# A change to a kernel

A Trainium2 kernel in raw Bass. Each change is traced through the code before it is run; then its result is given, and at the end why.

## The inputs

The reference program's inputs, by name, type and shape:

~~~text
x: float32 [3125, 256]
src: int32 [100000]
dst: int32 [100000]
edge_attr_128: float32 [100000, 128]
edge_weight: float32 [100000]
edge_weight_n2: float32 [100000]
L0_gnn_W1: float32 [256, 256]
L0_gnn_W2: float32 [256, 256]
L1_gnn_Wn: float32 [256, 256]
L1_gnn_bn: float32 [256]
L1_gnn_We: float32 [256, 128]
L1_gnn_be: float32 [256]
L1_gnn_attn: float32 [1, 1, 256]
L2_gnn_gamma: float32 [256]
L2_gnn_beta: float32 [256]
L2_gnn_W_in: float32 [256, 256]
L2_gnn_b_in: float32 [256]
L2_gnn_W_out: float32 [256, 256]
L2_gnn_b_out: float32 [256]
L2_gnn_W_x2i: float32 [512, 512]
L2_gnn_b_x2i: float32 [512]
L2_gnn_W_h2h: float32 [256, 512]
L3_gnn_W_conv: float32 [256, 128]
L3_gnn_b_conv: float32 [128]
L3_gnn_W_lin: float32 [128, 64]
L3_gnn_b_lin: float32 [64]
L3_gnn_W_dec1: float32 [64, 128]
L3_gnn_b_dec1: float32 [128]
L3_gnn_W_dec2: float32 [128, 256]
L3_gnn_b_dec2: float32 [256]
~~~

## The kernel

This version passes the check below. Parts that the changes do not touch are left out, as marked.

~~~python
import concourse.bass as bass
from concourse import mybir
from contextlib import ExitStack
fp32 = mybir.dt.float32
bf16 = mybir.dt.bfloat16
i32 = mybir.dt.int32
ALU = mybir.AluOpType
ACT = mybir.ActivationFunctionType
AX = mybir.AxisListType
ds = bass.ds
N = 3125
E = 100000
D = 256
DE = 128
P = 125
NB = N // P
EC = E // P
L = 128
BUCKETS = NB * NB
G = 8
RING = 4
PARTS = 4
W = G // PARTS
# ... lines 24 to 35 left out
EPS = 1e-5
EVEN = (slice(0, 112), slice(112, P))
class Steps:
    def __init__(self, sems, unroll, amount=1, i0=0, head=0):
        self.sems, self.unroll, self.amount, self.i0, self.head = sems, unroll, amount, i0, head
    def begin(self, eng):
        if self.i0 == 0:
            for sem in self.sems:
                eng.sem_inc(sem, self.head)
# ... lines 45 to 47 left out
                pool.dma_start(k["spare"][k["spare_rows"]:k["spare_rows"] + 1, :], k["ones"][0:1, :]).then_inc(sem, self.head)
# ... lines 49 to 51 left out
    def sem(self, j):
        return self.sems[j % len(self.sems)]
# ... lines 54 to 56 left out
    def after(self, eng, i, j):
        eng.wait_ge(self.sem(j), (self._count(i, j) + 1) * self.amount + self.head)
    def freed(self, eng, i, j):
        eng.wait_ge(self.sem(j), self._count(i, j) * self.amount + self.head)
class Chain:
    def __init__(self, eng, sem, start=0):
        self.eng, self.sem, self.start, self.n = eng, sem, start, 0
    def __call__(self, ins):
        self.n += 1
        ins.then_inc(self.sem, 1)
        self.eng.wait_ge(self.sem, self.start + self.n)
class Scope:
    def __init__(self, nc, ctx, tag):
        self.nc, self.ctx, self.tag = nc, ctx, tag
        self.sems = []
        self.regs = {}
    def sb(self, name, shape, dt=fp32):
        return self.ctx.enter_context(self.nc.sbuf_tensor(f"{self.tag}_{name}", shape, dt))
    def ps(self, name, shape, dt=fp32):
        return self.ctx.enter_context(self.nc.psum_tensor(f"{self.tag}_{name}", shape, dt))
    def sem(self, name):
        self.sems.append(self.ctx.enter_context(self.nc.semaphore(f"{self.tag}_{name}")))
        return self.sems[-1]
# ... lines 80 to 85 left out
def clear_semaphores(nc, scope):
    with nc.Block() as block:
        @block.gpsimd
        def _(pool):
            for sem in scope.sems:
                pool.sem_clear(sem)
def load_rows(sp, rows, sem):
    for tile, vector in rows:
        sp.dma_start(tile[:, :], vector.partition_broadcast(P)).then_inc(sem, 16)
# ... lines 95 to 105 left out
    def __init__(self, eng, s, name, table, most):
        self.eng, self.table, self.most = eng, table, most
        self.regs = s.registers(eng, name)
    def load(self, g):
        self.eng.load(self.regs, self.table[0:1, ds(G * g, G)])
    def some(self, a, b):
        return [self.eng.snap(r, min_val=0, max_val=self.most) for r in self.regs[a:b]]
def zero_tiles(nc, k, ps, a=0, b=7):
# ... lines 114 to 117 left out
    def __init__(self, s, parts):
        self.parts = parts
        self.buf = s.sb("ring", [L, RING, len(parts), G * P], bf16)
        self.landed = [s.sem(f"landed{r}") for r in range(RING)]
        self.arrived = s.sem("arrived")
    def on_sp(self, sp, k, read):
        hot = k["hot"]
        def load(g, j):
            for n, part in enumerate(self.parts):
                sp.dma_start(self.buf[:, j % RING, n, :], hot[ds(g, 1), :, part, :].rearrange("o p n -> (o p) n")
                             ).then_inc(self.landed[j % RING], 16)
# ... lines 129 to 152 left out
    ctx = ExitStack()
# ... lines 154 to 174 left out
        raw_in, rest_in, consts, filled, stored, padded = (
            a.sem(n) for n in ("raw_in", "rest_in", "consts", "filled", "stored", "padded"))
        chain_sem, pool_chain = a.sem("chain"), a.sem("pool_chain")
        split, moded, rowed, turned, blocks_out, fields_out = (
            a.sem(n) for n in ("split", "moded", "rowed", "turned", "blocks_out", "fields_out"))
        hot, counted, m5ed, summed, grouped, prefixed, mined, flipped, spread, vdone = (
            a.sem(n) for n in ("hot", "counted", "m5ed", "summed", "grouped", "prefixed", "mined", "flipped", "spread", "vdone"))
# ... lines 182 to 273 left out
                            ins = v.tensor_scalar(attnb[:, t, :], k["ones"][:, :], attnc[:, t:t + 1], None, ALU.mult)
# ... lines 275 to 304 left out
            def _(act):
                for t, (rows, plane) in enumerate(((dbr, dblkg), (sbr, sblkg))):
                    act.wait_ge(split, t + 1)
                    nc.scalar.copy(rows[:, :].rearrange("g (j p) -> g j p", j=C), by_node(plane)).then_inc(rowed, 1)
                for t, field in ((2, DST), (3, SRC), (4, WIN), (5, WOUT)):
                    act.wait_ge(turned, t + 1)
                    s = 8 * (t % 2)
                    nc.scalar.copy(stage[:, :, field].rearrange("p (g j) -> p g j", j=C),
                                   pT[0:P, s:s + 8, 0:GP].rearrange("p j g -> p g j")).then_inc(fields_out, 1)
# ... lines 314 to 356 left out
def phase_front(nc, k, edge_attr, A, X):
    ctx = ExitStack()
    with ctx:
# ... lines 360 to 383 left out
        ps = b.ps("ps", [128, 4096])
# ... lines 385 to 389 left out
        based, cols_hot, rows_hot, multiplied, dotted, picked, placed = (
            b.sem(n) for n in ("based", "cols_hot", "rows_hot", "multiplied", "dotted", "picked", "placed"))
# ... lines 392 to 395 left out
        rooted, firsts, listed, rowed, packed, needed, tabled, list_chain, tallied, shifted = (
            b.sem(n) for n in ("rooted", "firsts", "listed", "rowed", "packed", "needed", "tabled", "list_chain", "tallied", "shifted"))
        hots, used, moved, passed = (b.sem(n) for n in ("hots", "used", "moved", "passed"))
        fetched = [b.sem(f"fetched{r}") for r in range(RING)]
        saved = [b.sem(f"saved{r}") for r in range(RING)]
        stored = [b.sem(f"stored{r}") for r in range(2)]
# ... lines 402 to 405 left out
        with nc.Block() as block:
# ... lines 407 to 521 left out
                chain(v.tensor_copy(eye[:, :], k["ident"][0:NB, 0:NB]))
                chain(v.tensor_scalar(minus[:, :], k["ident"][0:NB, 0:NB], -1.0, None, ALU.mult))
# ... lines 524 to 647 left out
            def _(pe):
                t_ = nc.tensor
                def carry(i, u):
# ... lines 651 to 653 left out
                    for t in range(2):
                        part = theirs[0:NB, 1 - h, C, P + NB * t:P + NB * t + NB]
                        ins = t_.matmul(pC[h], eye[:, :], part.unsqueeze(1).to_broadcast([NB, C + 1, NB]), start=False, stop=False,
                                        skip_group_check=True)
                    ins.then_inc(counted, 1)
                def count(i, u):
# ... lines 660 to 662 left out
                    t_.matmul(pC[h][:, 0:1], k["zeros_bf"][0:P, 0:NB], k["zeros_bf"][0:P, 0:1], start=True, stop=False,
                              skip_group_check=True)
                    for c in range(C):
                        t_.matmul(pC[h][:, NB * (c + 1):NB * (C + 1)], ohd[:, u, c, :],
                                  ohs[:, u, c, :].unsqueeze(1).to_broadcast([P, C - c, NB]), start=False, stop=False,
                                  skip_group_check=True)
                def negate(i, u):
# ... lines 670 to 672 left out
                    t_.matmul(pC[h], minus[:, :], theirs[0:NB, h, :, P:P + NB], start=False, stop=False,
                              skip_group_check=True).then_inc(negated, 1)
# ... lines 675 to 719 left out
                with pe.Fori(0, NB // 5) as i:
                    for j in range(5):
                        d = 5 * i + j
                        g0, g1 = group_range(pe, k, d)
                        with pe.Fori(g0, g1) as g:
                            tiles = at.some(0, G)
                            pe.wait_ge(hots, g + 1)
                            for c in range(G):
# ... lines 728 to 733 left out
                                left, right = (ring[:, ds(g % RING, 1), field, c * P:(c + 1) * P].rearrange("p a n -> p (a n)")
                                               for field in (SRC, DST))
                                ins = t_.matmul(ps[0:P, ds(tiles[c], P)], left, right, start=False, stop=False,
                                                skip_group_check=True)
# ... lines 738 to 763 left out
def phase_lookup(nc, k, tag, part, values, per_turn, finish, prepare=None):
    ctx = ExitStack()
    with ctx:
# ... lines 767 to 771 left out
        turned = s.sb("turned", [P, 2, G * L], bf16)
        pt = s.ps("pt", [128, 2, G * L])
        pz = s.ps("pz", [128, 2, 512])
        z = s.sb("z", [L, 2, 2 * G])
        split, chain_sem = s.sem("split"), s.sem("chain")
        flipped, copied = s.sem("flipped"), s.sem("copied")
        looked = s.steps("looked", 2, 2, head=1)
        finished = s.steps("finished", 2, 2, head=1)
# ... lines 780 to 782 left out
            def _(sp):
                ring.on_sp(sp, k, [flipped])
# ... lines 785 to 834 left out
                chain(v.tensor_copy(ident_bf[:, :], k["ident"][:, :]))
# ... lines 836 to 855 left out
def phase_greatest(nc, k, logit, negated, scratch):
    ctx = ExitStack()
    with ctx:
# ... lines 859 to 864 left out
        ps = s.ps("ps", [128, 4096])
        greatest, diag, ones = s.sb("greatest", [P, NB]), scratch[:, :, 0:P], s.sb("ones", [P, L])
        read, grouped, floored, lowered, joined = (s.sem(n) for n in ("read", "grouped", "floored", "lowered", "joined"))
        passed, turned, ended = (s.sem(n) for n in ("passed", "turned", "ended"))
        def top(d):
            return top8[:, ds(d % 2, 1), :].rearrange("p a n -> p (a n)")
        with nc.Block() as block:
            @block.sync
            def _(sp):
                ring.on_sp(sp, k, [read])
            @block.vector
            def _(dve):
# ... lines 877 to 901 left out
                dve.wait_ge(turned, 1)
                v.tensor_reduce(greatest[:, :], ps[0:P, 0:NB * L].rearrange("p (b l) -> p b l", l=L), AX.X, ALU.max).then_inc(ended, 1)
                dve.wait_ge(ended, 1)
                for b in range(NB):
                    ins = v.tensor_scalar(diag[:, b, :], k["ident"][0:P, 0:P], greatest[:, b:b + 1], -1.0, ALU.mult, ALU.mult)
                ins.then_inc(ended, 1)
                dve.wait_ge(turned, 2)
                v.tensor_copy(negated, ps[:, 0:NB * L].rearrange("p (b l) -> p b l", l=L)[:, :, 0:P]).then_inc(ended, 1)
                dve.wait_ge(ended, 3)
            @block.scalar
            def _(act):
                def lower(d):
                    nc.scalar.copy(top(d), floor[:, :]).then_inc(lowered, 1)
                act.wait_ge(floored, 1)
                for d in range(2):
                    lower(d)
                with act.Fori(2, NB) as d:
                    act.wait_ge(joined, d - 1)
                    lower(d)
            @block.gpsimd
            def _(pool):
                nc.gpsimd.memset(ones[:, :], 1.0)
                nc.gpsimd.memset(floor[:, :], -BIG).then_inc(floored, 1)
            @block.tensor
            def _(pe):
                pe.wait_ge(joined, NB)
                for b in range(NB):
                    ins = nc.tensor.transpose(ps[0:P, L * b:L * b + L], tops[:, b, :], k["ident"][:, :])
                ins.then_inc(turned, 1)
# ... lines 931 to 934 left out
                ins.then_inc(turned, 1)
        clear_semaphores(nc, s)
class Count:
    def __init__(self, scope, name, head=0):
        self.sem, self.head = scope.sem(name), head
    def begin(self, eng):
        eng.sem_inc(self.sem, self.head)
    def after(self, eng, d):
        eng.wait_ge(self.sem, d + 1 + self.head)
    def freed(self, eng, d):
        eng.wait_ge(self.sem, d + 1)
def blocks_of(eng, step):
    step(0, 0, 0)
    with eng.Fori(0, (NB - 1) // 2) as i:
        step(2 * i + 1, 1, i)
        step(2 * i + 2, 0, i + 1)
def row(A, d):
    return A[:, ds(d, 1), :].rearrange("p a n -> p (a n)")
class RowNorm:
    CHAINED = 5
    def __init__(self, s):
        self.stats, self.mv = s.sb("stats", [P, 2, 6]), s.sb("mv", [P, 2, 2])
        self.ve, self.sd, self.rs = s.sb("ve", [P, 2]), s.sb("sd", [P, 2]), s.sb("rs", [P, 2])
        self.shifted, self.rooted = Count(s, "shifted"), Count(s, "rooted")
        self.passed = s.sem("passed")
    def on_dve(self, nc, dve, chain, d, h, r, y):
# ... lines 961 to 965 left out
        dve.sem_inc(self.shifted.sem, 1)
# ... lines 967 to 969 left out
    def on_act(self, nc, act, d, h):
        self.shifted.after(act, d)
        nc.scalar.activation(self.sd[:, h:h + 1], self.ve[:, h:h + 1], ACT.Sqrt).then_inc(self.rooted.sem, 1)
def phase_gemm(nc, k, tag, X, weights, width, rows, chained, epilogue, fetch=None):
    KC = D // 128
    ctx = ExitStack()
    with ctx:
# ... lines 977 to 979 left out
        tiles = {name: s.sb(name, [P, vec.shape[-1]]) for name, vec in rows.items()}
        pt = s.ps("pt", [128, 2, 512])
        po = s.ps("po", [128, 2, 512])
        ready, chain_sem = s.sem("ready"), s.sem("chain")
        fetched = [s.sem(f"fetched{f}") for f in range(5)] if fetch is not None else []
        turned, copied, multiplied, finished = (Count(s, n, 2) for n in ("turned", "copied", "multiplied", "finished"))
        n_ready = 16 * (len(weights) + len(rows))
        with nc.Block() as block:
            @block.sync
            def _(sp):
                for wd, c0, n in weights:
                    sp.dma_start(w[:, :, c0:c0 + n], wd.rearrange("(t c) n -> c t n", c=128)).then_inc(ready, 16)
                load_rows(sp, [(tiles[name], vec) for name, vec in rows.items()], ready)
                for f, sem in enumerate(fetched):
                    for rows_of in EVEN:
                        sp.dma_start(X[rows_of, 5 * f:5 * f + 5, 0:D], fetch[5 * f:5 * f + 5, rows_of, :].rearrange("b p n -> p b n")
                                     ).then_inc(sem, 16)
            @block.scalar
            def _(act):
                copied.begin(act)
                def step(d, h, n):
                    turned.after(act, d)
                    multiplied.freed(act, d)
                    nc.scalar.copy(xt[:, h, :, :], pt[:, h, 0:KC * 128].rearrange("p (t q) -> p t q", q=128)[:, :, 0:P]
                                   ).then_inc(copied.sem, 1)
                blocks_of(act, step)
            @block.tensor
            def _(pe):
                t_ = nc.tensor
                def turn(d, h):
# ... lines 1010 to 1012 left out
                    ins.then_inc(turned.sem, 1)
                def multiply(d, h):
# ... lines 1015 to 1018 left out
                    ins.then_inc(multiplied.sem, 1)
                pe.wait_ge(ready, n_ready)
# ... lines 1021 to 1030 left out
            def _(dve):
                dve.wait_ge(ready, n_ready)
                finished.begin(dve)
                def step(d, h, n):
                    chain = Chain(dve, chain_sem, d * chained)
                    multiplied.after(dve, d)
                    epilogue(dve, chain, d, po[0:P, h, :], tiles)
                    assert chain.n == chained, (tag, chain.n)
                    dve.sem_inc(finished.sem, 1)
                blocks_of(dve, step)
        clear_semaphores(nc, s)
PIECES = 5
PB = NB // PIECES
LOOK = 2 * PIECES
class Linear:
    KC = D // 128
    def __init__(self, nc, s, k, x, rowed, weights, rows, chained, finish):
        self.nc, self.k, self.x, self.rowed, self.weights, self.chained, self.finish = nc, k, x, rowed, weights, chained, finish
# ... lines 1049 to 1051 left out
        self.tiles = {name: tile for name, (tile, _) in self.rows.items()}
        self.pt, self.po = s.ps("pt", [128, 2, 512]), s.ps("pl", [128, 2, 512])
        self.ready, self.chain_sem = s.sem("ready"), s.sem("lchain")
        self.n_ready = 16 * (1 + len(rows))
        self.turned, self.copied, self.multiplied, self.finished = (
            Count(s, n, 2) for n in ("turned", "copied", "multiplied", "finished"))
    def load(self, sp):
        sp.dma_start(self.w[:, :, :], self.weights.rearrange("(t c) n -> c t n", c=128)).then_inc(self.ready, 16)
        load_rows(sp, self.rows.values(), self.ready)
    def pe_begin(self, pe):
        self.turned.begin(pe)
        self.multiplied.begin(pe)
    def pe(self, pe, q, d, h, n):
        t_ = self.nc.tensor
        if q == 1:
# ... lines 1067 to 1070 left out
            ins.then_inc(self.turned.sem, 1)
        if q == 3:
            pe.wait_ge(self.ready, self.n_ready)
# ... lines 1074 to 1077 left out
            ins.then_inc(self.multiplied.sem, 1)
    def act_begin(self, act):
        self.copied.begin(act)
    def act(self, act, d, h, n):
        self.turned.after(act, d)
        self.multiplied.freed(act, d)
        self.nc.scalar.copy(self.xt[:, h, :, :], self.pt[:, h, 0:self.KC * 128].rearrange("p (t q) -> p t q", q=128)[:, :, 0:P]
                            ).then_inc(self.copied.sem, 1)
    def dve_begin(self, dve):
        dve.wait_ge(self.ready, self.n_ready)
        self.finished.begin(dve)
    def dve(self, dve, d, h, n):
        chain = Chain(dve, self.chain_sem, d * self.chained)
        self.multiplied.after(dve, d)
        self.finish(dve, chain, d, self.po[0:P, h, :], self.tiles)
        assert chain.n == self.chained, chain.n
# ... lines 1094 to 1178 stand in the diff
        s = Scope(nc, ctx, tag)
        T = s.sb("T", [L, LOOK, PB * P])
        x = s.sb("x", [P, 2, width])
        tmp = s.sb("tmp", [P, 2, width])
        po = s.ps("po", [128, 2, 512])
        landed = [s.sem(f"landed{f}") for f in range(LOOK)]
        used, chain_sem = s.sem("used"), s.sem("chain")
        rowed = Count(s, "rowed", 2)
        row_of, on_act = make_row(s)
        tail = make_tail(s, x, rowed)
        with nc.Block() as block:
            @block.sync
            def _(sp):
                def piece(d, q):
                    sp.dma_start(T[:, PIECES * (d % 2) + q, :], k["counts"][d, :, q * PB * P:(q + 1) * PB * P]
                                 ).then_inc(landed[PIECES * (d % 2) + q], 16)
# ... lines 1195 to 1199 left out
                for d in range(2, NB):
                    for q in range(PIECES):
                        sp.wait_ge(used, PIECES * (d - 2) + q + 1)
                        piece(d, q)
            @block.tensor
            def _(pe):
                def step(d, h, n):
                    rowed.freed(pe, d)
                    for q in range(PIECES):
                        pe.wait_ge(landed[PIECES * h + q], 16 * n + 16)
# ... lines 1210 to 1213 left out
                        ins.then_inc(used, 1)
# ... lines 1215 to 1221 left out
            def _(act):
                def step(d, h, n):
                    if not isinstance(d, int) or d > 0:
                        tail.act(act, d - 1, 1 - h, n - 1 + h)
                    if on_act:
                        on_act(act, d, h, x, rowed)
                tail.act_begin(act)
                blocks_of(act, step)
                tail.act(act, NB - 1, (NB - 1) % 2, NB // 2)
            @block.vector
            def _(dve):
                def step(d, h, n):
                    if not isinstance(d, int) or d > 0:
                        tail.dve(dve, d - 1, 1 - h, n - 1 + h)
                    chain = Chain(dve, chain_sem, d * chained)
                    dve.wait_ge(used, PIECES * d + PIECES)
                    chain(nc.vector.tensor_tensor(tmp[:, h, :], po[0:P, h, 0:width], row(H, d)[:, 0:width], ALU.add))
                    row_of(dve, chain, d, h, tmp[:, h, :], x[:, h, :], tail.tiles)
                    assert chain.n == chained, (tag, chain.n)
                    dve.sem_inc(rowed.sem, 1)
                rowed.begin(dve)
                tail.dve_begin(dve)
                blocks_of(dve, step)
                tail.dve(dve, NB - 1, (NB - 1) % 2, NB // 2)
# ... lines 1246 to 1251 stand in the diff
    with ctx:
        s = Scope(nc, ctx, tag)
        ring = Ring(s, (SRC, DST))
        lf, rf = (SRC, DST) if by_dst else (DST, SRC)
        left, right = s.sb("left", [L, PARTS, W, P]), s.sb("right", [L, PARTS, W, P])
        T = [scratch[:, :, h * P:h * P + P] if scratch is not None else s.sb(f"T{h}", [P, NB, P]) for h in range(2)]
        ps = s.ps("ps", [128, 4096])
        moved, last_moved = s.sem("moved"), s.sem("last_moved")
        left_ready, right_ready, used = (s.steps(n, PARTS, PARTS, head=1) for n in ("left", "right", "used"))
        half = 12 if by_dst else 16
        summed, read = (s.sem("summed"), s.sem("read")) if by_dst else (None, None)
        pairs = -(-NB // 2)
        multiplied, added = (None, None) if by_dst else (s.steps("multiplied", 2, pairs), s.steps("added", 2, pairs))
        product = (lambda h, n=width: ps[0:P, 3584 - 512 * (h % 2):3584 - 512 * (h % 2) + n])
        s.read = read
# ... lines 1267 to 1281 left out
        def tiles_free(eng, d, n):
            if n == 2 and by_dst:
                eng.wait_ge(summed, d - 1)
# ... lines 1285 to 1287 left out
        with nc.Block() as block:
            @block.sync
            def _(sp):
                ring.on_sp(sp, k, [left_ready.sem(PARTS - 1), rights_read])
            @block.tensor
            def _(pe):
                t_ = nc.tensor
                def multiply(d, h, after_last):
                    if by_dst:
# ... lines 1297 to 1301 left out
                        ins.then_inc(summed, 1)
                        return
                    pe.wait_ge(moved, 2 * d + 2)
                    for r in range(pairs):
# ... lines 1306 to 1312 left out
                        ins.then_inc(multiplied.sem(r), 1)
                def step(d, h, n):
# ... lines 1315 to 1320 left out
                    with pe.Fori(g0, g1) as g:
                        at.load(g)
                        for f in range(PARTS):
# ... lines 1324 to 1330 left out
                            ins.then_inc(used.sem(f), 1)
# ... lines 1332 to 1338 left out
            def _(act):
# ... lines 1340 to 1349 left out
                def take(d):
                    act.wait_ge(summed, d + 1)
                    nc.scalar.copy(hooks["rows"](act, d), product(0)).then_inc(read, 1)
                def step(d, h, n):
# ... lines 1354 to 1361 left out
                    nc.scalar.copy(T[h][:, 0:half, :], tiles_of(ps)[:, 0:half, 0:P]).then_inc(moved, 1)
# ... lines 1363 to 1374 left out
            def _(dve):
                v = nc.vector
                def add(d):
                    for r in range(pairs):
                        out = hooks["sum"][:, 2 * r:min(2 * r + 2, NB), :].rearrange("p b n -> p (b n)")
                        multiplied.after(dve, d, r)
                        v.tensor_tensor(out, out, product(r, out.shape[-1]), ALU.add).then_inc(added.sem(r), 1)
# ... lines 1382 to 1406 left out
                def step(d, h, n):
# ... lines 1408 to 1442 left out
            def _(pool):
                hooks["pool"](pool)
        clear_semaphores(nc, s)
def phase_attended(nc, k, H, X, scratch, attention):
    PER = 9
    def make(s):
        b = {n: s.sb(n, [P, w]) for n, w in (("den", 1), ("stats", 6), ("mv", 2), ("ve", 1), ("sd", 1), ("rs", 1), ("r", D))}
        sums = s.sb("sums", [P, D + 1])
        varied, rooted, chain_sem, passed, finished = (s.sem(n) for n in ("varied", "rooted", "chain", "passed", "finished"))
        def rows(act, d):
            return sums[:, :]
        def act(act, d):
            act.wait_ge(varied, d + 1)
            nc.scalar.activation(b["sd"][:, :], b["ve"][:, :], ACT.Sqrt).then_inc(rooted, 1)
        def dve(dve, d):
            v = nc.vector
            den, stats, mv, ve, sd, rs, r = (b[n][:, :] for n in ("den", "stats", "mv", "ve", "sd", "rs", "r"))
# ... lines 1460 to 1477 left out
def phase_gated_in(nc, k, H):
    def make(s):
        y = s.sb("y", [P, D])
        stored = s.sem("stored")
        def pool(pool):
            with pool.Fori(0, NB) as d:
                pool.wait_ge(s.read, d + 1)
                pool.dma_start(k["cat"][ds(d, 1), :, 0:D].rearrange("o p n -> (o p) n"), y[:, :]).then_inc(stored, 16)
            pool.wait_ge(stored, 16 * NB)
# ... lines 1487 to 1508 left out
            chain(v.tensor_tensor(z, z, k["edges"][:, ds(c, 2 * G), EDGE], ALU.add))
# ... lines 1510 to 1515 left out
def phase_batch_norm(nc, k, X, Hn, Q, gamma, beta):
    PART = NB // 5
    ctx = ExitStack()
    with ctx:
        s = Scope(nc, ctx, "bn")
        mean, scale, root = s.sb("mean", [P, D]), s.sb("scale", [P, D]), s.sb("root", [P, D])
        gm, bt = s.sb("gm", [P, D]), s.sb("bt", [P, D])
        pm, pv = s.ps("pm", [P, D]), s.ps("pv", [P, D])
        loaded, meaned, centred, squared, varied, shifted, rooted, chain_sem, done, stored = (
            s.sem(n) for n in ("loaded", "meaned", "centred", "squared", "varied", "shifted", "rooted", "chain", "done", "stored"))
        parts = [slice(PART * f, PART * f + PART) for f in range(5)]
        with nc.Block() as block:
            @block.sync
            def _(sp):
                load_rows(sp, [(gm, gamma), (bt, beta)], loaded)
                for f, part in enumerate(parts):
                    sp.wait_ge(done, f + 1)
                    for rows_of in EVEN:
                        sp.dma_start(k["cat"][part, rows_of, D:2 * D].rearrange("b p n -> p b n"), Hn[rows_of, part, 0:D]
                                     ).then_inc(stored, 16)
                sp.wait_ge(stored, 16 * 10)
# ... lines 1537 to 1539 left out
                    ins = nc.tensor.matmul(pm[:, :], k["ones"][0:P, :], X[:, q, :], start=(q == 0), stop=(q == NB - 1))
# ... lines 1541 to 1544 left out
                        ins = nc.tensor.matmul(pv[:, :], k["ones"][0:P, :], Q[:, q, :], start=(q == 0), stop=(q == NB - 1))
                ins.then_inc(varied, 1)
            @block.scalar
            def _(act):
                for f, part in enumerate(parts):
                    act.wait_ge(centred, f + 1)
                    nc.scalar.activation(Q[:, part, :], Hn[:, part, 0:D], ACT.Square).then_inc(squared, 1)
                act.wait_ge(shifted, 1)
                nc.scalar.activation(root[:, :], scale[:, :], ACT.Sqrt).then_inc(rooted, 1)
            @block.vector
            def _(dve):
                v = nc.vector
                chain = Chain(dve, chain_sem)
# ... lines 1558 to 1561 left out
                for part in parts:
                    v.tensor_tensor(Hn[:, part, 0:D], X[:, part, :], wide(mean), ALU.subtract).then_inc(centred, 1)
                dve.wait_ge(varied, 1)
                v.tensor_scalar(scale[:, :], pv[:, :], 1.0 / N, EPS, ALU.mult, ALU.add).then_inc(shifted, 1)
                dve.wait_ge(rooted, 1)
# ... lines 1567 to 1571 left out
        clear_semaphores(nc, s)
def phase_gates(nc, k, X, a_out, w_x2i, b_x2i, w_h2h, w_conv, out):
    KC, LAG = 3 * D // 128, 2
    ctx = ExitStack()
    with ctx:
        s = Scope(nc, ctx, "upd")
        spread = (lambda q: k["edges"][0:P, EC * q:EC * q + EC, :].rearrange("p (b c) f -> p b (c f)", b=NB))
# ... lines 1579 to 1581 left out
        bias = s.sb("bias", [P, 2 * D])
        pre, gate = s.sb("pre", [P, 2, 2 * D]), s.sb("gate", [P, 2, 2 * D])
        r = s.sb("r", [P, 2, D])
        pt, po = s.ps("pt", [128, 2, 1024]), s.ps("po", [128, 2, 512])
        py, pw = s.ps("py", [128, 512]), s.ps("pw", [128, 512])
        nm = RowNorm(s)
        ready, chain_sem, out_chain = s.sem("ready"), s.sem("chain"), s.sem("out_chain")
        fetched = [s.sem(f"fetched{f}") for f in range(5)]
        turned, copied, multiplied, biased, gated, finished = (
# ... lines 1591 to 1600 left out
        with nc.Block() as block:
            @block.sync
            def _(sp):
# ... lines 1604 to 1611 left out
                sp.dma_start(w[:, 0:4, :], w_x2i.rearrange("(t c) n -> c t n", c=128)).then_inc(ready, 16)
                sp.dma_start(w[:, 4:6, :], w_h2h.rearrange("(t c) n -> c t n", c=128)).then_inc(ready, 16)
                sp.dma_start(wc[:, :, :], w_conv.rearrange("(t c) n -> c t n", c=128)).then_inc(ready, 16)
# ... lines 1615 to 1618 left out
            def _(pe):
                t_ = nc.tensor
                parts = (a_in, a_out, Hn)
                def turn(d):
# ... lines 1623 to 1627 left out
                    ins.then_inc(turned.sem, 1)
                def multiply(d):
# ... lines 1630 to 1633 left out
                    ins.then_inc(multiplied.sem, 1)
# ... lines 1635 to 1648 left out
                pe.wait_ge(ready, 64)
# ... lines 1650 to 1662 left out
            def _(act):
                def copy(d, h):
                    turned.after(act, d)
                    multiplied.freed(act, d)
                    nc.scalar.copy(xt[:, h, :, :], pt[:, h, 0:KC * 128].rearrange("p (t q) -> p t q", q=128)[:, :, 0:P]
                                   ).then_inc(copied.sem, 1)
# ... lines 1669 to 1672 left out
                def step(d, h, last, lag):
# ... lines 1674 to 1689 left out
            def _(dve):
# ... lines 1691 to 1693 left out
                    v.tensor_scalar(row(out, d)[:, 0:DE], pw[0:P, 0:DE], k["dinv"][:, ds(d, 1)], None, ALU.mult
                                    ).then_inc(y_scaled.sem, 1)
                def step(d, h, last, lag):
                    chain = Chain(dve, chain_sem, d * PER)
# ... lines 1698 to 1711 left out
                    dve.sem_inc(finished.sem, 1)
                dve.wait_ge(ready, 64)
# ... lines 1714 to 1718 left out
        clear_semaphores(nc, s)
# ... lines 1720 to 1724 left out
            def _(dve):
                nc.vector.memset(A[:, :, D:D + 1], 1.0)
def build_program(nc, a, out):
    ctx = ExitStack()
    with ctx:
        s = Scope(nc, ctx, "all")
        def dram(name, shape):
            return nc.dram_tensor(name, shape, fp32).ap()
        X, A, B = s.sb("X", [P, NB, D]), s.sb("A", [P, NB, D + 1]), s.sb("B", [P, NB, D])
        columns = (lambda q: A[:, :, :].rearrange("p b n -> p (b n)")[:, EC * q:EC * q + EC])
        k = {
            "iota": s.sb("iota", [128, P]), "iota_bf": s.sb("iota_bf", [128, P], bf16),
            "ones": s.sb("ones", [128, P]), "zeros_bf": s.sb("zeros_bf", [128, 512], bf16),
            "ident": s.sb("ident", [128, 128]),
            "group_start": s.sb("group_start", [1, 32], i32), "tile_at": s.sb("tile_at", [1, NCA], i32),
            "parts_at": {SRC: s.sb("parts_at", [1, NCA], i32)},
            "dinv": s.sb("dinv", [P, NB]), "hs": s.sb("hs", [P, NB]),
# ... lines 1742 to 1748 stand in the diff
        v = nc.vector
        with ExitStack() as fronts:
            f = Scope(nc, fronts, "ord")
            k["front"] = {"dblk": columns(0), "sblk": columns(1),
                          "stage": B[:, :, :].rearrange("p b (c f) -> p (b c) f", f=F),
                          "iop": f.sb("iop", [128, 1]), "gp1": f.sb("gp1", [128, 1]), "io25": f.sb("io25", [128, NB]),
                          "shift": f.sb("shift", [NB, 9 * NB]), "ioc": f.sb("ioc", [128, NCA]),
                          "base": f.sb("base", [NB, NB]), "first": f.sb("first", [NB, NB]), "grp": f.sb("grp", [NB, 1]),
                          "g0": f.sb("g0", [NB, 1]), "last": f.sb("last", [NB, 1]), "need_at": f.sb("need_at", [1, NGA], i32),
                          "vrow": f.sb("vrow", [P, DE]), "becol": f.sb("becol", [P, 1])}
            phase_count(nc, k, a["src"], a["dst"], a["edge_weight"], a["edge_weight_n2"],
                        a["L1_gnn_We"], a["L1_gnn_be"], a["L1_gnn_attn"], A, B, X)
            phase_front(nc, k, a["edge_attr_128"], A, X)
        def scaled_to(out, width):
            def epilogue(dve, chain, d, po, tiles):
                chain(v.tensor_scalar(row(out, d)[:, 0:width], po[:, 0:width], k["dinv"][:, ds(d, 1)], None, ALU.mult))
            return epilogue
        def hidden(s):
            def on_row(dve, chain, d, h, t, x, tiles):
                chain(v.tensor_scalar(x, t, k["dinv"][:, ds(d, 1)], 0.0, ALU.mult, ALU.max))
            return on_row, None
        def normed(s):
            nm = RowNorm(s)
            def on_row(dve, chain, d, h, t, x, tiles):
                chain(v.scalar_tensor_tensor(t, t, k["dinv"][:, ds(d, 1)], row(X, d), ALU.mult, ALU.add))
                nm.on_dve(nc, dve, chain, d, h, t, x)
            def on_act(act, d, h, x, rowed):
                nm.on_act(nc, act, d, h)
                rowed.after(act, d)
                nc.scalar.copy(row(X, d), x[:, h, :])
# ... lines 1779 to 1782 left out
                                         accum_out=k["hs"][:, ds(d, 1)]))
        phase_gemm(nc, k, "w1", X, [(a["L0_gnn_W1"], 0, D)], D, {}, 1, scaled_to(A, D), fetch=x0)
        phase_conv(nc, k, "c1", A, D, 2, hidden, lambda s, x, rowed: Linear(
            nc, s, k, x, rowed, a["L0_gnn_W2"], {}, 1, scaled_to(B, D)))
        phase_conv(nc, k, "c2", B, D, 2 + RowNorm.CHAINED, normed, lambda s, x, rowed: Linear(
            nc, s, k, x, rowed, a["L1_gnn_WnT"],
            {"bn": a["L1_gnn_bn"], "attn": a["L1_gnn_attn"].rearrange("o h n -> (o h n)")}, 2, with_logit))
        ones_column(nc, A)
        phase_attention(nc, k, A, X, B)
        phase_batch_norm(nc, k, X, A, B, a["L2_gnn_gamma"], a["L2_gnn_beta"])
        def biased(dve, chain, d, po, tiles):
            chain(v.tensor_tensor(row(B, d), po[:, 0:D], tiles["bi"][:, :], ALU.add))
            chain(v.tensor_tensor(row(A, d)[:, 0:D], po[:, D:2 * D], tiles["bo"][:, :], ALU.add))
        phase_gemm(nc, k, "wio", A, [(a["L2_gnn_W_in"], 0, D), (a["L2_gnn_W_out"], D, D)], 2 * D,
                   {"bi": a["L2_gnn_b_in"], "bo": a["L2_gnn_b_out"]}, 2, biased)
# ... lines 1798 to 1810 stand in the diff
        'L3_gnn_W_lin', 'L3_gnn_b_lin', 'L3_gnn_W_dec1', 'L3_gnn_b_dec1', 'L3_gnn_W_dec2', 'L3_gnn_b_dec2']
def kernel(**inputs):
    import numpy as _np
    import concourse.bacc as _bacc
    from concourse import mybir as _mybir
    from concourse.bass_utils import run_bass_kernel_spmd as _run
    nc = _bacc.Bacc("TRN2", target_bir_lowering=False, num_devices=1)
    arrays, args = {}, {}
    for name in _INS:
        a = _np.asarray(inputs[name])
        if name == 'L1_gnn_Wn':
            name, a = 'L1_gnn_WnT', a.T
        a = _np.ascontiguousarray(a)
        arrays[f"in_{name}_dram"] = a
        args[name] = nc.dram_tensor(f"in_{name}_dram", a.shape, _mybir.dt.from_np(a.dtype), kind="ExternalInput").ap()
# ... lines 1826 to 1829 left out
~~~

## The check

Each version is built for the chip and then run in the instruction-level simulator with its race detector on. The run must end, and the outputs must be finite and agree with the reference within bounds. A version can fail by a data race, a semaphore race, a deadlock, NaN or inf, wrong values, a read of memory that it has not written, or a refusal by the build. The simulator fills memory that was never written with NaN and refuses most reads of bytes that still belong to an earlier tile. The race detector takes semaphore waits and drains, with what follows from them, as order. Queue order serves between TensorE's matmuls and transposes, except in the row-tile case below; on another engine it does not order a compute instruction's write after an earlier compute instruction's read, whatever the distance. It also counts as data races, when nothing orders them, two engines on one PSUM bank and 32-partition quadrant, reads included; two matmuls from different row tiles of one tiling mode into one bank and quadrant; and two Pool instructions in which different Q7 cores both read or both write the same 16 partitions, the cores being counted from each operand's start partition. A wait on an engine's compute instruction covers its earlier compute instructions. Most reads of SBUF or PSUM bytes last written under another tensor's name are refused, padding included.

## Change 1, to the kernel above

~~~diff
--- before.py
+++ after.py
@@ -1094,85 +1094,6 @@
         dve.sem_inc(self.finished.sem, 1)
     def pool(self, pool):
         pass
-class Decoder:
-    CHAINED = 2 + RowNorm.CHAINED
-    def __init__(self, nc, s, k, x, rowed, X, a, out):
-        self.nc, self.k, self.x, self.rowed, self.X, self.a, self.out = nc, k, x, rowed, X, a, out
-        self.H0, self.H1 = a["L3_gnn_W_lin"].shape
-        H0, H1 = self.H0, self.H1
-        self.ht, self.zt, self.dt = s.sb("ht", [H0, 2, P]), s.sb("zt", [H1, 2, P]), s.sb("dt", [H0, 2, P])
-        self.wl, self.w1, self.w2 = s.sb("wl", [H0, H1]), s.sb("w1", [H1, H0]), s.sb("w2", [H0, D])
-        self.bl, self.b1, self.b2 = s.sb("bl", [H1, 1]), s.sb("b1", [H0, 1]), s.sb("b2", [P, D])
-        self.r, self.y = s.sb("r", [P, 2, D]), s.sb("y", [P, 2, D])
-        self.pt, self.pz, self.pd = (s.ps(n, [128, 512]) for n in ("pt", "pz", "pd"))
-        self.po = s.ps("pl", [128, 2, 512])
-        self.nm = RowNorm(s)
-        self.tiles = {"bc": s.sb("bc", [P, DE])}
-        self.ready, self.chain_sem = s.sem("ready"), s.sem("lchain")
-        self.turned, self.copied, self.lined, self.z_ready, self.decoded, self.d_ready = (
-            Count(s, n) for n in ("turned", "copied", "lined", "z_ready", "decoded", "d_ready"))
-        self.multiplied, self.finished = (Count(s, n, 2) for n in ("multiplied", "finished"))
-        self.stored = [s.sem(f"stored{h}") for h in range(2)]
-    def load(self, sp):
-        a = self.a
-        sp.dma_start(self.wl[:, :], a["L3_gnn_W_lin"]).then_inc(self.ready, 16)
-        sp.dma_start(self.w1[:, :], a["L3_gnn_W_dec1"]).then_inc(self.ready, 16)
-        sp.dma_start(self.w2[:, :], a["L3_gnn_W_dec2"]).then_inc(self.ready, 16)
-        sp.dma_start(self.bl[:, :], a["L3_gnn_b_lin"].unsqueeze(1)).then_inc(self.ready, 16)
-        sp.dma_start(self.b1[:, :], a["L3_gnn_b_dec1"].unsqueeze(1)).then_inc(self.ready, 16)
-        load_rows(sp, [(self.b2, a["L3_gnn_b_dec2"]), (self.tiles["bc"], a["L3_gnn_b_conv"])], self.ready)
-    def pe_begin(self, pe):
-        self.multiplied.begin(pe)
-    def pe(self, pe, q, d, h, n):
-        t_ = self.nc.tensor
-        if q == 0:
-            self.rowed.after(pe, d)
-            t_.transpose(self.pt[:, 0:P], self.x[:, h, :], self.k["ident"][0:P, 0:P]).then_inc(self.turned.sem, 1)
-        if q == 1:
-            pe.wait_ge(self.ready, 16 * 7)
-            self.copied.after(pe, d)
-            t_.matmul(self.pz[0:self.H1, 0:P], self.wl[:, :], self.ht[:, h, :], start=True, stop=True).then_inc(self.lined.sem, 1)
-        if q == 2:
-            self.z_ready.after(pe, d)
-            t_.matmul(self.pd[0:self.H0, 0:P], self.w1[:, :], self.zt[:, h, :], start=True, stop=True).then_inc(self.decoded.sem, 1)
-        if q == 3:
-            self.d_ready.after(pe, d)
-            self.finished.freed(pe, d)
-            t_.matmul(self.po[0:P, h, 0:D], self.dt[:, h, :], self.w2[:, :], start=True, stop=True).then_inc(self.multiplied.sem, 1)
-    def act_begin(self, act):
-        act.wait_ge(self.ready, 16 * 7)
-    def act(self, act, d, h, n):
-        sc = self.nc.scalar
-        self.turned.after(act, d)
-        sc.copy(self.ht[:, h, :], self.pt[:, 0:P]).then_inc(self.copied.sem, 1)
-        self.lined.after(act, d)
-        sc.activation(self.zt[:, h, :], self.pz[0:self.H1, 0:P], ACT.Identity, bias=self.bl[:, :]).then_inc(self.z_ready.sem, 1)
-        self.decoded.after(act, d)
-        self.multiplied.freed(act, d)
-        sc.activation(self.dt[:, h, :], self.pd[0:self.H0, 0:P], ACT.Relu, bias=self.b1[:, :]).then_inc(self.d_ready.sem, 1)
-        self.nm.on_act(self.nc, act, d, h)
-    def dve_begin(self, dve):
-        dve.wait_ge(self.ready, 16 * 7)
-        self.finished.begin(dve)
-    def dve(self, dve, d, h, n):
-        v = self.nc.vector
-        chain = Chain(dve, self.chain_sem, d * self.CHAINED)
-        self.multiplied.after(dve, d)
-        chain(v.tensor_tensor(self.r[:, h, :], self.po[0:P, h, 0:D], self.b2[:, :], ALU.add))
-        chain(v.tensor_tensor(self.r[:, h, :], self.r[:, h, :], row(self.X, d)[:, 0:D], ALU.add))
-        dve.wait_ge(self.stored[h], 16 * n + 16)
-        self.nm.on_dve(self.nc, dve, chain, d, h, self.r[:, h, :], self.y[:, h, :])
-        assert chain.n == self.CHAINED
-        dve.sem_inc(self.finished.sem, 1)
-    def pool(self, pool):
-        def step(d, h, n):
-            pool.wait_ge(self.finished.sem, d + 3)
-            pool.dma_start(self.out[ds(d, 1)].rearrange("o p n -> (o p) n"), self.y[:, h, :]).then_inc(self.stored[h], 16)
-        for h, sem in enumerate(self.stored):
-            pool.dma_start(self.k["spare"][6 + h:7 + h, :], self.k["ones"][0:1, :]).then_inc(sem, 16)
-        blocks_of(pool, step)
-        pool.wait_ge(self.stored[0], 16 * 14)
-        pool.wait_ge(self.stored[1], 16 * 13)
 def phase_conv(nc, k, tag, H, width, chained, make_row, make_tail):
     ctx = ExitStack()
     with ctx:
@@ -1246,6 +1167,179 @@
             @block.gpsimd
             def _(pool):
                 tail.pool(pool)
+        clear_semaphores(nc, s)
+SET, SLOTS = 4, 9
+def phase_decode(nc, k, H, X, scratch, a, out):
+    ctx = ExitStack()
+    with ctx:
+        s = Scope(nc, ctx, "c3")
+        H0, H1 = a["L3_gnn_W_lin"].shape
+        sets = [range(d, min(d + SET, NB)) for d in range(0, NB, SET)]
+        WIDE = PB * P
+        more = s.sb("more", [L, SLOTS - PIECES, SET * WIDE])
+        spread = k["edges"][:, :, :].rearrange("l c f -> l (c f)")
+        dinv_row = s.sb("dinv_row", [H0, NB * P])
+        left = PIECES * SET * WIDE
+        xs, ht, turned_row = s.sb("xs", [H0, SET * P]), spread[:, left:left + SET * P], spread[0:NB, left + SET * P:left + SET * P + P]
+        zt, dt = s.sb("zt", [H1, SET * P]), s.sb("dt", [H0, 2, SET * P])
+        wl, w1, w2 = s.sb("wl", [H0, H1]), s.sb("w1", [H1, H0]), s.sb("w2", [H0, D])
+        bc, bl, b1, b2 = s.sb("bc", [H0, 1]), s.sb("bl", [H1, 1]), s.sb("b1", [H0, 1]), s.sb("b2", [P, D])
+        r, y = scratch[:, 0:SET, :], scratch[:, SET:3 * SET, :].rearrange("p (h m) n -> p h m n", h=2)
+        stats, mv = s.sb("stats", [P, SET, 6]), s.sb("mv", [P, SET, 2])
+        ve, sd, rs = s.sb("ve", [P, SET]), s.sb("sd", [P, SET]), s.sb("rs", [P, SET])
+        po, pl = s.ps("po", [128, 2, 512]), s.ps("pl", [128, 2, 512])
+        pz, pd = s.ps("pz", [128, 512]), s.ps("pd", [128, 512])
+        landed = [s.sem(f"landed{f}") for f in range(SLOTS)]
+        ready, flipped, rowed, kept, dinv_in, chain_sem = (
+            s.sem(n) for n in ("ready", "flipped", "rowed", "kept", "dinv_in", "chain"))
+        used, summed, scaled, relued, lined, z_ready, decoded, d_ready, multiplied, added = (
+            s.sem(n) for n in ("used", "summed", "scaled", "relued", "lined", "z_ready", "decoded", "d_ready", "multiplied", "added"))
+        shifted, rooted, normed = (s.sem(n) for n in ("shifted", "rooted", "normed"))
+        stored = [s.sem(f"stored{h}") for h in range(2)]
+        def piece(n, ds_):
+            slot, w = n % SLOTS, len(ds_) * WIDE
+            tile = (spread[:, slot * SET * WIDE:slot * SET * WIDE + w] if slot < PIECES else more[:, slot - PIECES, 0:w])
+            return tile.rearrange("p (d n) -> p d n", n=WIDE)
+        with nc.Block() as block:
+            @block.sync
+            def _(sp):
+                def load(i, q):
+                    n, group = PIECES * i + q, sets[i]
+                    if n >= SLOTS:
+                        sp.wait_ge(used, n - SLOTS + 1)
+                    sp.dma_start(piece(n, group), k["counts"][group[0]:group[-1] + 1, :, q * WIDE:(q + 1) * WIDE]
+                                 .rearrange("d p n -> p d n")).then_inc(landed[n % SLOTS], 16)
+                for i in range(len(sets)):
+                    for q in range(PIECES):
+                        load(i, q)
+            @block.tensor
+            def _(pe):
+                t_ = nc.tensor
+                def tail(i, q):
+                    h, w = i % 2, len(sets[i]) * P
+                    if q == 0:
+                        pe.wait_ge(relued, i + 1)
+                        if i > 0:
+                            pe.wait_ge(z_ready, i)
+                        t_.matmul(pz[0:H1, 0:w], wl[:, :], ht[:, 0:w], start=True, stop=True).then_inc(lined, 1)
+                    if q == 1:
+                        pe.wait_ge(z_ready, i + 1)
+                        if i > 0:
+                            pe.wait_ge(d_ready, i)
+                        t_.matmul(pd[0:H0, 0:w], w1[:, :], zt[:, 0:w], start=True, stop=True).then_inc(decoded, 1)
+                    if q >= 2:
+                        pe.wait_ge(d_ready, i + 1)
+                        for m in range(2 * q - 4, min(2 * q - 2, len(sets[i]))):
+                            n = SET * i + m
+                            if n >= 2:
+                                pe.wait_ge(added, n - 1)
+                            t_.matmul(pl[0:P, n % 2, 0:D], dt[:, h, m * P:m * P + P], w2[:, :], start=True, stop=True
+                                      ).then_inc(multiplied, 1)
+                t_.transpose(pz[0:NB, 0:P], k["dinv"][:, :], k["ident"][0:P, 0:P]).then_inc(flipped, 1)
+                pe.wait_ge(rowed, 1)
+                pe.wait_ge(ready, 16 * 7)
+                for i, group in enumerate(sets):
+                    w = len(group) * P
+                    if i >= 2:
+                        pe.wait_ge(scaled, i - 1)
+                    for m, d in enumerate(group):
+                        t_.matmul(po[0:H0, i % 2, m * P:m * P + P], H[:, d, 0:H0], k["ident"][0:P, 0:P], start=True, stop=False,
+                                  skip_group_check=True)
+                    for q in range(PIECES):
+                        n = PIECES * i + q
+                        pe.wait_ge(landed[n % SLOTS], 16 * (n // SLOTS) + 16)
+                        for t in range(PB):
+                            b = PB * q + t
+                            ins = t_.matmul(po[0:H0, i % 2, 0:w], H[:, b, 0:H0], piece(n, group)[0:P, :, t * P:t * P + P],
+                                            start=False, stop=(b == NB - 1), skip_group_check=True)
+                        ins.then_inc(used, 1)
+                        if q == PIECES - 1:
+                            pe.sem_inc(summed, 1)
+                        if i > 0 and q < 4:
+                            tail(i - 1, q)
+                for q in range(4):
+                    tail(len(sets) - 1, q)
+            @block.scalar
+            def _(act):
+                act.dma_start(wl[:, :], a["L3_gnn_W_lin"]).then_inc(ready, 16)
+                act.dma_start(w1[:, :], a["L3_gnn_W_dec1"]).then_inc(ready, 16)
+                act.dma_start(w2[:, :], a["L3_gnn_W_dec2"]).then_inc(ready, 16)
+                act.dma_start(bl[:, :], a["L3_gnn_b_lin"].unsqueeze(1)).then_inc(ready, 16)
+                act.dma_start(b1[:, :], a["L3_gnn_b_dec1"].unsqueeze(1)).then_inc(ready, 16)
+                act.dma_start(bc[:, :], a["L3_gnn_b_conv"].unsqueeze(1)).then_inc(ready, 16)
+                act.dma_start(b2[:, :], a["L3_gnn_b_dec2"].partition_broadcast(P)).then_inc(ready, 16)
+                act.wait_ge(flipped, 1)
+                nc.scalar.copy(turned_row, pz[0:NB, 0:P]).then_inc(rowed, 1)
+                act.wait_ge(rowed, 1)
+                act.dma_start(k["dinv_rows"][:, :], turned_row).then_inc(kept, 16)
+                act.wait_ge(kept, 16)
+                act.dma_start(dinv_row[:, :], k["dinv_rows"].rearrange("b p -> (b p)").partition_broadcast(H0)).then_inc(dinv_in, 16)
+                act.wait_ge(ready, 16 * 7)
+                for i, group in enumerate(sets):
+                    w, h = len(group) * P, i % 2
+                    act.wait_ge(scaled, i + 1)
+                    if i > 0:
+                        act.wait_ge(lined, i)
+                    nc.scalar.activation(ht[:, 0:w], xs[:, 0:w], ACT.Relu, bias=bc[:, :]).then_inc(relued, 1)
+                    act.wait_ge(lined, i + 1)
+                    if i > 0:
+                        act.wait_ge(decoded, i)
+                    nc.scalar.activation(zt[:, 0:w], pz[0:H1, 0:w], ACT.Identity, bias=bl[:, :]).then_inc(z_ready, 1)
+                    act.wait_ge(decoded, i + 1)
+                    if i > 1:
+                        act.wait_ge(multiplied, SET * (i - 1))
+                    nc.scalar.activation(dt[:, h, 0:w], pd[0:H0, 0:w], ACT.Relu, bias=b1[:, :]).then_inc(d_ready, 1)
+                    act.wait_ge(shifted, i + 1)
+                    nc.scalar.activation(sd[:, 0:len(group)], ve[:, 0:len(group)], ACT.Sqrt).then_inc(rooted, 1)
+            @block.vector
+            def _(dve):
+                v = nc.vector
+                chain = Chain(dve, chain_sem)
+                def scale(i):
+                    group, w = sets[i], len(sets[i]) * P
+                    dve.wait_ge(summed, i + 1)
+                    if i > 0:
+                        dve.wait_ge(relued, i)
+                    v.tensor_tensor(xs[:, 0:w], po[0:H0, i % 2, 0:w], dinv_row[:, group[0] * P:group[0] * P + w], ALU.mult
+                                    ).then_inc(scaled, 1)
+                def final(i):
+                    group, h = sets[i], i % 2
+                    for m, d in enumerate(group):
+                        n = SET * i + m
+                        dve.wait_ge(multiplied, n + 1)
+                        v.tensor_tensor(r[:, m, :], pl[0:P, n % 2, 0:D], b2[:, :], ALU.add).then_inc(added, 1)
+                        dve.wait_ge(added, n + 1)
+                        chain(v.tensor_tensor(r[:, m, :], r[:, m, :], X[:, d, :], ALU.add))
+                        chain(v.bn_stats(stats[:, m, :], r[:, m, :]))
+                        ins = v.bn_aggr(mv[:, m, :], stats[:, m, :])
+                    chain(ins)
+                    g = len(group)
+                    if i > 0:
+                        dve.wait_ge(rooted, i)
+                    v.tensor_scalar(ve[:, 0:g], mv[:, 0:g, 1], EPS, None, ALU.add).then_inc(shifted, 1)
+                    dve.wait_ge(rooted, i + 1)
+                    chain(v.reciprocal(rs[:, 0:g], sd[:, 0:g]))
+                    if i > 1:
+                        dve.wait_ge(stored[h], 16 * (i // 2))
+                    for m in range(g):
+                        ins = v.tensor_scalar(y[:, h, m, :], r[:, m, :], mv[:, m, 0:1], rs[:, m:m + 1], ALU.subtract, ALU.mult)
+                    ins.then_inc(normed, 1)
+                    dve.wait_ge(normed, i + 1)
+                dve.wait_ge(ready, 16 * 7)
+                dve.wait_ge(dinv_in, 16)
+                scale(0)
+                for i in range(1, len(sets)):
+                    final(i - 1)
+                    scale(i)
+                final(len(sets) - 1)
+            @block.gpsimd
+            def _(pool):
+                for i, group in enumerate(sets):
+                    pool.wait_ge(normed, i + 1)
+                    pool.dma_start(out[group[0]:group[-1] + 1].rearrange("d p n -> p d n"), y[:, i % 2, 0:len(group), :]
+                                   ).then_inc(stored[i % 2], 16)
+                pool.wait_ge(stored[0], 16 * 4)
+                pool.wait_ge(stored[1], 16 * 3)
         clear_semaphores(nc, s)
 def phase_weighted(nc, k, tag, by_dst, H, width, weight, make, attention=None, scratch=None):
     ctx = ExitStack()
@@ -1742,7 +1836,7 @@
             "hot": nc.dram_tensor("hot", [NGA, L, 2, G * P], bf16).ap(), "slots": dram("slots", [L, NCA, F]),
             "dblk_rows": nc.dram_tensor("dblk_rows", [GP, C * P], bf16).ap(),
             "sblk_rows": nc.dram_tensor("sblk_rows", [GP, C * P], bf16).ap(),
-            "counts": dram("counts", [NB, L, NB * P]), "cat": dram("cat", [NB, P, 2 * D]),
+            "counts": dram("counts", [NB, L, NB * P]), "dinv_rows": dram("dinv_rows", [NB, P]), "cat": dram("cat", [NB, P, 2 * D]),
             "edges": s.sb("edges", [L, NCA, F]), "spare": dram("spare", [8, P]), "sent": [s.sem(f"sent{h}") for h in range(2)],
         }
         x0 = a["x"].rearrange("(b p) n -> b p n", p=P)
@@ -1798,13 +1892,7 @@
         phase_gated_in(nc, k, B)
         phase_gated_out(nc, k, A, B)
         phase_gates(nc, k, X, B, a["L2_gnn_W_x2i"], a["L2_gnn_b_x2i"], a["L2_gnn_W_h2h"], a["L3_gnn_W_conv"], A)
-        def relued(s):
-            def on_row(dve, chain, d, h, t, x, tiles):
-                chain(v.scalar_tensor_tensor(t, t, k["dinv"][:, ds(d, 1)], tiles["bc"][:, :], ALU.mult, ALU.add))
-                chain(v.tensor_scalar(x, t, 0.0, None, ALU.max))
-            return on_row, None
-        phase_conv(nc, k, "c3", A, DE, 3, relued, lambda s, x, rowed: Decoder(
-            nc, s, k, x, rowed, X, a, out.rearrange("(b p) n -> b p n", p=P)))
+        phase_decode(nc, k, A, X, B, a, out.rearrange("(b p) n -> b p n", p=P))
 _INS = ['x', 'src', 'dst', 'edge_attr_128', 'edge_weight', 'edge_weight_n2', 'L0_gnn_W1', 'L0_gnn_W2', 'L1_gnn_Wn',
         'L1_gnn_bn', 'L1_gnn_We', 'L1_gnn_be', 'L1_gnn_attn', 'L2_gnn_gamma', 'L2_gnn_beta', 'L2_gnn_W_in', 'L2_gnn_b_in',
         'L2_gnn_W_out', 'L2_gnn_b_out', 'L2_gnn_W_x2i', 'L2_gnn_b_x2i', 'L2_gnn_W_h2h', 'L3_gnn_W_conv', 'L3_gnn_b_conv',
~~~

### Trace

1. Hunks, in the diff's order.
 - Hunk 1 removes `Decoder` with its semaphores, its spare-row DMAs and PSUM tiles `pt`, `pz`, `pd`, `pl`.
 - Hunk 2 adds `phase_decode`. It has nine piece slots (five in `edges`, four in `more`), `ht` and `turned_row` in `edges`, and `r` and `y` in B. PSUM holds `po`, `pl` (two banks each), `pz` and `pd`. It has new semaphores on every engine.
 - Hunk 3 adds the DRAM tensor `dinv_rows` [25, 125].
 - Hunk 4 replaces the `c3` call by `phase_decode(nc, k, A, X, B, a, ...)`.

2. Removed waits. `Decoder.pool` waited for its own stores, and `phase_conv` still serves c1 and c2 with `Linear`. Nothing outside `Decoder` waits on a removed semaphore in the printed lines. Closed.

3. Space. `more` is 4 x 2500 x 4 = 40000 bytes, `dinv_row` 12500, `xs`, `zt` and `dt` 8000, and the weights, biases and statistics about 3100. X, A and B take 76900. `edges`, `tile_at` and `parts_at` cost about 40 bytes per column of NCA, and NCA stands in lines left out. The slice `spread[..., 13125]` needs NCA of at least 1641 if F is 8. No total can be formed, and neither question can be closed from the printed lines.

4. PSUM count: 2 + 2 + 1 + 1 = 6 banks of 8. Output width is at most 4 x 125 = 500 fp32, below 512. Closed.

5. Piece slots. Sets are 7: six of 4 and one of 1, so n runs from 0 to 34. Load n=9 waits `used` >= 1, the end of piece 0, which used slot 0. PE waits `landed[n % SLOTS], 16 * (n // SLOTS) + 16`: n=9 waits 32 on slot 0, and n=34 waits 64 on slot 7. Each slot has one load in flight, since the next load waits for its use. Slot 4 ends at float 12500, where `ht` starts, and `turned_row` starts at 13000. No overlap.

6. The dinv row. PE transposes into `pz[0:NB, 0:P]`, ACT waits `flipped`, copies, waits `rowed`, stores to `dinv_rows`, waits `kept` >= 16, then loads `dinv_row`. DVE waits `dinv_in` >= 16. PE waits `rowed` before any other use of `pz`. Each read follows its writer's completion.

7. The tail chain. Set 0: `relued` 1 lets `lined` go; `z_ready` 1 lets `decoded` go; `d_ready` 1 lets the four last matmuls go. `pl` at n=2 waits `added` >= 1, so bank 0 was read. `dt[h]` at i=2 waits `multiplied` >= 4, the end of set 0. The last set, of one block, issues n=24 at q=2 and nothing at q=3. `xs` waits `relued`, `ht` waits `lined`, `zt` waits `decoded`.

 Could the engines wait in a ring? In set i PE runs tail(i-1), which needs scale(i-1). That follows final(i-2), whose matmuls PE issued in set i-1. No cycle.

8. DVE. `bn_stats` and the X add are chained, and the last `bn_aggr` is chained, which covers the earlier ones. `ve` waits `rooted` >= i before rewriting. `y[:, h]` waits `stored[h]` >= 16*(i//2): i=2 waits 16, i=6 waits 48 on `stored[0]`. Pool ends at 64 and 48 for 4 and 3 stores. Closed.

9. The signal that `po` is complete.
 `ins.then_inc(used, 1)`, then
 `if q == PIECES - 1: pe.sem_inc(summed, 1)`.
 DVE: `dve.wait_ge(summed, i + 1)`, then it reads `po[0:H0, i % 2, 0:w]`.
 Question: does `summed` follow the last matmul's completion? The completion increment attached to that matmul is on `used`, and PE does not wait on it before the `sem_inc`. The Trainium skill's PSUM page says a semaphore operation is executed on the sequencer, which waits only for earlier instructions to be dispatched, so its increment can fire while the matmul is in flight. An increment attached to the matmul, or one on a drain, is a completion signal.

 The printed `sem_inc` calls that signal data on DVE come after `chain(...)`, which waits for the instruction; `dve.sem_inc(rowed.sem, 1)` is one. Here nothing plays that part.

10. Does another path order the read? For set 0, `scale(0)` waits `ready`, `dinv_in` and `summed`. `dinv_in` descends from the first transpose, not from the sums. `used` is waited on only by SP. For set 1, `final(0)` waits on `multiplied`, raised by tail(0, 2) and tail(0, 3), issued before q=4 of set 1; the last five matmuls of q=4 come after. So nothing but `summed` covers them. DVE's read of bank 0 of `po` can meet PE's last matmul writing the same bank, all four quadrants. The finding is an unordered PSUM access from the first set on, in all seven sets.

11. Accumulation in `po`. Each set opens with, for m = 0..3,
 `t_.matmul(po[0:H0, i % 2, m * P:m * P + P], H[:, d, 0:H0], ident, start=True, stop=False, skip_group_check=True)`.
 The PSUM page gives the zero region of a first matmul as the whole 2 KiB bank on the quadrants written. So m=1 clears the bits that m=0 set, and after m=3 only columns 375 to 499 carry bits. The piece matmul at b=0 with `start=False` covers columns 0 to 499: it overwrites 0 to 374 and adds to 375 to 499. H of the first three blocks of each full set is lost; the one-block last set is right. The earlier `count` step opens a bank with one `start=True` matmul only and then uses `start=False`, so the two schemes differ.

 The loss is one self term against roughly 32 neighbour terms per node, finite and sizeable before the normalisation. This is a wrong-value fault, certain, met at the comparison.

12. Other operands. `H[:, d, 0:H0]` has 125 partitions and H0 columns; `piece(...)[0:P, :, t*P:...]` is [125, 4, 125] against a flat output of 500, the same kind of flat output against a three-dimensional moving operand as in `count`. B is rewritten under its own name before `r` and `y` are read. No further fault here.

13. Weighing. Two faults stand. Step 11 gives wrong sums on every schedule but shows only when outputs are compared. Step 9 leaves DVE's read of `po` unordered with PE's last matmul, which the race detector can report during the run, at set 0. The one doubt is whether the simulator treats PE's `sem_inc` as covering the earlier matmuls; if it does, wrong values come instead. The forecast is a data race on `po`, with wrong values next.

Verdict before the run: it fails with a data race (chance of passing: 3 in 100).

### Result

The version failed with a data race.

~~~text
PsumBankConflict: PSUM bank conflict (core 0): DVE READ(c3_po) and the earlier PE WRITE(c3_po) both use PSUM bank 0, partitions 0-31, and nothing orders them: the earlier instruction is PE instruction #14327 and engine DVE is only synchronized with PE instructions through #14298.
Prior Instruction I-18559 :  PE Matmult out=[dt.float32@c3_po_set:[[1024, 128], [1, 500]]] in=[dt.float32@all_edges_set+10500:[[13312, 125], [625, 4], [1, 125]], dt.float32@all_A_set+6168:[[6425, 125], [1, 128]]] start_tensor_calc=False stop_tensor_calc=True tile_size=(128, 128) tile_position=(0, 0)  update:S[c3_used]++1
Current Instruction I-18969 : DVE TensorTensor wait:S[c3_summed]>=1 out=[dt.float32@c3_xs_set:[[500, 128], [1, 500]]] in=[dt.float32@c3_po_set:[[1024, 128], [1, 500]], dt.float32@c3_dinv_row_set:[[3125, 128], [1, 500]]] op=AluOpType.mult  update:S[c3_scaled]++1
~~~

## Trying a fix

Step 9 found it: `c3_summed` covers PE only through #14298, while #14327, carrying `c3_used`, still writes bank 0 of `c3_po`. DVE needs matmul completion; waiting on `used`, as `phase_conv` does, supplies it. Step 11's repeated bank openings in `po` are mended too.

~~~diff
--- before.py
+++ after.py
@@ -1193,6 +1193,6 @@
         ready, flipped, rowed, kept, dinv_in, chain_sem = (
             s.sem(n) for n in ("ready", "flipped", "rowed", "kept", "dinv_in", "chain"))
-        used, summed, scaled, relued, lined, z_ready, decoded, d_ready, multiplied, added = (
-            s.sem(n) for n in ("used", "summed", "scaled", "relued", "lined", "z_ready", "decoded", "d_ready", "multiplied", "added"))
+        used, scaled, relued, lined, z_ready, decoded, d_ready, multiplied, added = (
+            s.sem(n) for n in ("used", "scaled", "relued", "lined", "z_ready", "decoded", "d_ready", "multiplied", "added"))
         shifted, rooted, normed = (s.sem(n) for n in ("shifted", "rooted", "normed"))
         stored = [s.sem(f"stored{h}") for h in range(2)]
@@ -1244,5 +1244,5 @@
                         pe.wait_ge(scaled, i - 1)
                     for m, d in enumerate(group):
-                        t_.matmul(po[0:H0, i % 2, m * P:m * P + P], H[:, d, 0:H0], k["ident"][0:P, 0:P], start=True, stop=False,
+                        t_.matmul(po[0:H0, i % 2, m * P:m * P + P], H[:, d, 0:H0], k["ident"][0:P, 0:P], start=(m == 0), stop=False,
                                   skip_group_check=True)
                     for q in range(PIECES):
@@ -1254,6 +1254,4 @@
                                             start=False, stop=(b == NB - 1), skip_group_check=True)
                         ins.then_inc(used, 1)
-                        if q == PIECES - 1:
-                            pe.sem_inc(summed, 1)
                         if i > 0 and q < 4:
                             tail(i - 1, q)
@@ -1298,5 +1296,5 @@
                 def scale(i):
                     group, w = sets[i], len(sets[i]) * P
-                    dve.wait_ge(summed, i + 1)
+                    dve.wait_ge(used, PIECES * i + PIECES)
                     if i > 0:
                         dve.wait_ge(relued, i)
~~~

Each set raises `used` five times, so 5 * i + 5 is reached at the last matmul of set i, and 35 at the last set. Later increments follow on PE in order. With `start=(m == 0)` the bank is cleared once; the other three blocks find clear bits and overwrite, then the pieces add. The waits in the tail close on a recount. What remains is a fault in values or in left-out lines that the race hid. Chance of passing: 88 in 100.

The patched version passed the check.

The run confirms that the wait on `used`, with the other edits, passes; the patched version was not run on a chip. The patch cures the race and gives up only the unsafe early read. "`c3_summed` covers PE only through #14298" misreads the message, which gives that number for all of DVE's synchronization; it likely came by `dinv_in`. The printed runs do not show whether those openings alone would fail the check.

## Why change 1 failed

The deciding rule is the Trainium skill's PSUM page: a semaphore operation on the sequencer waits only for earlier instructions to be dispatched, so with no wait or drain before it that covers the matmul, it does not signal the matmul's completion. Before the change, `phase_conv` kept to it: DVE ran `dve.wait_ge(used, PIECES * d + PIECES)` before reading `po`, and `used` was raised on matmuls. A chip could be harmed too: the page has such an overlap raise `PSUM_COLLISION` and mostly return wrong data (not run).

The trace in hindsight. The forecast was right, decided by step 9, with step 10 closing the other paths; 10's account of `dinv_in` fits #14298, which is 29 below #14327 (4 opening and 25 piece matmuls) and so likely the dinv transpose. Step 11's "certain, met at the comparison" claims more than the runs bear out, and so do "wrong sums on every schedule" and "with wrong values next" in step 13: the first run ended at the race, and the patched version changed both places at once. By the PSUM page's whole-bank clear, the four openings are still a hazard on a chip (not run). Step 3 rested on left-out lines; the message's edges row of 13312 covers 13125, and the patched version's build settles space. Step 13's doubt about `sem_inc` is settled: the detector does not let it cover earlier matmuls.

To carry over. When a consumer's wait moves to a standalone `sem_inc` on TensorE, check that TensorE waits for the producing matmul's completion before it. Otherwise attach the increment to the matmul itself or put it on a drain.
